# A change to a kernel

A Trainium2 kernel in raw Bass. Each change is traced through the code before it is run; then its result is given, and at the end why.

## The inputs

From the reference program:

~~~python
kernel_name = 'mk_decoder_preln_d4_seqx_r8_30cd80'
~~~

The reference program's inputs, by name, type and shape:

~~~text
x: float32 [8, 128, 256]
ctx_2048: float32 [8, 128, 256]
mask_BxS2_if1: int32 [8, 128]
mask_BxS2_bk0: bool [8, 128]
L0_attn_Wu: float32 [256, 256]
L0_attn_bu: float32 [256]
L0_attn_Wv: float32 [256, 256]
L0_attn_bv: float32 [256]
L0_attn_Wg1: float32 [64, 256]
L0_attn_bg1: float32 [64]
L0_attn_Wg2: float32 [256, 64]
L0_attn_bg2: float32 [256]
L0_attn_conv_w: float32 [256, 1, 3]
L0_attn_conv_b: float32 [256]
L0_xattn_w: float32 [256]
L0_xattn_u: float32 [256]
L0_ffn_router_w: float32 [32, 256]
L0_ffn_gate_w: float32 [32, 96, 256]
L0_ffn_up_w: float32 [32, 96, 256]
L0_ffn_down_w: float32 [32, 256, 96]
L1_attn_Wq: float32 [256, 256]
L1_attn_Wk: float32 [256, 64]
L1_attn_Wv: float32 [256, 64]
L1_attn_Wo: float32 [256, 256]
L1_xattn_wq: float32 [256, 2048]
L1_xattn_wk: float32 [256, 512]
L1_xattn_wv: float32 [256, 512]
L1_xattn_wo: float32 [2048, 256]
L1_xattn_wk_ctx: float32 [256, 512]
L1_xattn_wv_ctx: float32 [256, 512]
L1_xattn_q_norm_w: float32 [128]
L1_xattn_k_norm_w: float32 [128]
L1_ffn_gate_w: float32 [256, 8]
L1_ffn_gate_b: float32 [8]
L1_ffn_expert_w: float32 [8, 256, 256]
L1_ffn_expert_b: float32 [8, 256]
L2_attn_W_in: float32 [256, 1288]
L2_attn_conv_w: float32 [768, 4]
L2_attn_conv_b: float32 [768]
L2_attn_dt_bias: float32 [8]
L2_attn_A_log: float32 [8]
L2_attn_D_param: float32 [8]
L2_attn_norm_w: float32 [512]
L2_attn_W_out: float32 [512, 256]
L2_xattn_w_q: float32 [256, 256]
L2_xattn_w_k: float32 [64, 256]
L2_xattn_w_v: float32 [64, 256]
L2_xattn_w_o: float32 [256, 256]
L2_xattn_b_o: float32 [256]
L2_ffn_w_gate: float32 [1024, 256]
L2_ffn_w_up: float32 [1024, 256]
L2_ffn_w_down: float32 [256, 1024]
L3_attn_in_proj_w: float32 [2112, 256]
L3_attn_conv1d_weight: float32 [1536, 1, 4]
L3_attn_conv1d_bias: float32 [1536]
L3_attn_z_bias: float32 [512]
L3_attn_D: float32 [64]
L3_attn_out_proj_w: float32 [256, 512]
L3_ffn_Wr: float32 [16, 256]
L3_ffn_br: float32 [16]
L3_ffn_W1: float32 [1024, 256]
L3_ffn_W2: float32 [256, 1024]
~~~

## The kernel

This version passes the check below. Parts that the changes do not touch are left out, as marked.

~~~python
from contextlib import ExitStack
import numpy as np
import concourse.bass as bass
from concourse import mybir
P = 128
NB = 8
D = 256
N = NB * P
G = 512
BANKS = 8
NEG = -1e30
LOW, IMM = -3.0e38, -3.3e38
# ... lines 13 to 17 left out
CST = dict(ident=128, tri=128, strict=128, ones=128, causal=128, cos1=128, sin1=128,
# ... lines 19 to 26 left out
W_L1F = dict(gate=16, e=4096)
W_L2A = dict(inp=2 * 1288, out=1024)
W_L2X = dict(q=512, k=512, v=128, o=512)
W_L2F = dict(gate=2048, up=2048, down=2048)
# ... lines 31 to 55 left out
def plans():
# ... lines 57 to 59 left out
    guv = [[(k, rc, g) for g in range(2) for k in ("gate", "u", "v")] for rc in range(2)]
# ... lines 61 to 69 left out
    for m in range(CHUNKS):
        l += [(k, m, g) for g in range(2) for k in ("gate", "up")]
# ... lines 72 to 113 left out
    for what, b in quantised_order():
        if what == "in":
            l += [(k, b, h) for h in range(2) for k in ("gate", "up")]
# ... lines 117 to 207 left out
def build(nc, a, out):
    plan = plans()
    job_of, bank_of, use_of = banks(plan)
    with ExitStack() as ctx:
# ... lines 212 to 217 left out
        cst_t, vec_t = sb("cst", ncst), sb("vec", nvec)
# ... lines 219 to 228 left out
        PS = ctx.enter_context(nc.psum_tensor("PS", [P, BANKS * G], F32))
        def cst(name, p0=0, p1=P):
            return cst_t[p0:p1, slice(*cst_at[name])]
# ... lines 232 to 260 left out
            def next(self):
                self.taken += 1
                return self.taken
        act_to_pe, dve_to_pe = Handoff("act_to_pe"), Handoff("dve_to_pe")
        act_to_dve, dve_to_act = Handoff("act_to_dve"), Handoff("dve_to_act")
# ... lines 266 to 299 left out
        dve_step, dve_last = stepper("dve_own")
        act_step, act_last = stepper("act_own")
        def bank(j, rows=P, cols=G):
            return PS[0:rows, bank_of[j] * G:bank_of[j] * G + cols]
        def full(j):
            return bank_full[bank_of[j]], use_of[j] + 1
# ... lines 306 to 309 left out
        def r3(ap, b):
            return ap.rearrange("p (a b) -> p a b", b=b)
        def xt(c, lo, hi, T=None):
# ... lines 313 to 315 left out
        def W(arena, sizes, name, lo=0, hi=None, p1=P, base=0):
# ... lines 317 to 319 left out
        def wk(lo, n, p0=0, p1=P):
            return work[p0:p1, lo:lo + n]
        def wkb(lo, n, p0=0, p1=P):
# ... lines 323 to 509 left out
        def _(pool):
# ... lines 511 to 528 left out
            for part in range(3):
# ... lines 530 to 532 left out
                nc.gpsimd.tensor_copy(r3(pick[lo:lo + 32, :], 32), cst("ident", lo, lo + 32)[:, lo:lo + 32].unsqueeze(2).to_broadcast([32, 32, 32])).then_inc(pick_ready, 1)
# ... lines 534 to 573 left out
            def turn(q, cos, sin):
                h = lambda ap, lo: ap[lo:lo + 64]
                t = r3(pool_rot, P)
                bc = lambda ap, lo, n: ap[lo:lo + n, :].unsqueeze(1).to_broadcast([n, 4, P])
# ... lines 578 to 616 left out
            nc.gpsimd.tensor_copy(r3(decay_left(0, 8)[0:64, :], 64), cst("ident", 0, 64)[:, 0:64].unsqueeze(1).to_broadcast([64, 16, 64])).then_inc(decay_rows, 1)
            pool.wait_ge(decay_rows, 1)
            nc.gpsimd.tensor_scalar(decay_left(0, 8)[64:96, :].rearrange("p (u f z) -> p u f z", f=2, z=64),
                                    by_half.unsqueeze(1).unsqueeze(3).to_broadcast([32, 8, 2, 64]), -1.0, None, ALU.mult).then_inc(decay_rows, 1)
# ... lines 621 to 630 left out
            for i, n in enumerate(("gate", "up", "down")):
# ... lines 632 to 696 left out
            for slot in (0, 4):
                nc.gpsimd.tensor_copy(decay_right(slot, 4)[64:96, :].rearrange("p (u h z) -> p u h z", h=8, z=64),
                                      by_head.unsqueeze(1).unsqueeze(3).to_broadcast([32, 4, 8, 64])).then_inc(decay_rows, 1)
                pool.wait_ge(decay_rows, 3 + slot // 4)
            nc.gpsimd.tensor_copy(r3(by_channel, 8), identb[0:64, 0:64].unsqueeze(2).to_broadcast([64, 64, 8])).then_inc(by_channel_ready, 1)
            pool.wait_ge(steps_ready, 1)
            for g in range(2):
# ... lines 704 to 707 left out
                nc.gpsimd.tensor_tensor(r3(rx, 64), r3(rx, 64), vec("D3").unsqueeze(1).to_broadcast([P, 4, 64]), ALU.mult).then_inc(skip_rates, 1)
# ... lines 709 to 711 left out
                def scale_x(i):
                    for c in range(4):
                        x8 = l3a_x(i).rearrange("p (a c w) -> p a c w", c=4, w=32)[:, :, c, c * 8:c * 8 + 8]
                        by = lambda per_head: per_head[:, i * 64:(i + 1) * 64].rearrange("p (a c) -> p a c", c=4)[:, :, c].unsqueeze(2)
                        nc.gpsimd.tensor_tensor(l3a_xa(i).rearrange("p (a c w) -> p a c w", c=4, w=8)[:, :, c, :], x8[0:64],
                                                by(to_end).to_broadcast([64, 16, 8]), ALU.mult).then_inc(x_scaled, 1)
                        nc.gpsimd.tensor_tensor(wk(i * G, G).rearrange("p (a c w) -> p a c w", c=4, w=8)[:, :, c, :], x8,
                                                by(rx).to_broadcast([P, 16, 8]), ALU.mult).then_inc(x_scaled, 1)
                for i in range(3):
                    scale_x(i)
                for u in range(0, 32, 2):
# ... lines 723 to 728 left out
                    nc.gpsimd.tensor_tensor(r3(l3a_g(u), 64), r3(l3a_g(u), 64), shared.unsqueeze(1).to_broadcast([P, 8, 64]), ALU.mult).then_inc(even_scores, 1)
# ... lines 730 to 732 left out
        def _(pe):
# ... lines 734 to 787 left out
            def heads(layer, wo, pad):
                kbd = r3(wk(0, 8 * N), N)
                for key in heads_plan(SUMS_AT if layer == "l2x" else None):
# ... lines 791 to 798 left out
                    if key[0] == "s":
# ... lines 800 to 806 left out
                        for u, o in zip(units, os):
# ... lines 808 to 810 left out
                            else:
                                mm(r3(o, P), identb[:, :], pad[:, b * P:(b + 1) * P].unsqueeze(1).to_broadcast([P, 4, P]), True, False)
# ... lines 813 to 865 left out
            for rc in range(2):
# ... lines 867 to 869 left out
                for g in range(2):
                    o = begin("l0a", "gate", rc, g)
# ... lines 872 to 924 left out
            for m in range(CHUNKS + 1):
                if m < CHUNKS:
# ... lines 927 to 929 left out
                    for g in range(2):
                        for i, n in enumerate(("gate", "up")):
# ... lines 932 to 1165 left out
            for what, b in quantised_order():
                if what == "qt":
                    quantised_transposes("l2f", 1)
                if what == "in":
                    g, t = b // 4, b % 4 * P
                    for h in range(2):
                        for i, n in enumerate(("gate", "up")):
# ... lines 1173 to 1204 left out
            def running_sums():
                pe.wait_ge(steps_ready, 1)
                sums = [begin("l3a", "cum", half) for half in range(2)]
                for half, o in enumerate(sums):
                    lo = 64 * half
                    for b in range(NB):
                        ins = nc.tensor.matmul(o[0:64, b * 64:b * 64 + 64], wk(14336 + b * 64, 64, lo, lo + 64), cst("tri", lo, lo + 64)[:, lo:lo + 64],
# ... lines 1212 to 1383 left out
        def _(act):
# ... lines 1385 to 1411 left out
            for rc in range(2):
                if rc == 1:
                    evac("l0a", "ctx", CT, (0, 1))
                for g in range(2):
                    j = J("l0a", "gate", rc, g)
                    act.wait_ge(*full(j))
                    f(wk(1024 + rc * N + g * G, G), bank(j), ACT.Sigmoid, bias=vec("bg2", rc)).then_inc(*act_step(act_to_dve))
# ... lines 1419 to 1423 left out
            f(sm(140, 4), sm(128, 4), ACT.Exp).then_inc(*act_step(act_to_dve))
            for c in range(2):
                kp, ek, _, e = l0x_tiles(c)
                act.wait_ge(dve_to_act.sem, dve_to_act.next())
                f(ek, kp, ACT.Exp).then_inc(*act_step(act_to_dve))
                f(e, kp, ACT.Exp, bias=sm(134 + c, 1)).then_inc(*act_step(act_to_dve))
# ... lines 1430 to 1465 left out
            f(wk(4096, 256), wk(4096, 256), ACT.Exp).then_inc(*act_step(act_to_dve))
            for m in range(CHUNKS):
                for g in range(2):
                    j = J("l0f", "gate", m, g)
# ... lines 1470 to 1510 left out
            def heads(layer):
                for key in heads_plan(SUMS_AT if layer == "l2x" else None):
# ... lines 1513 to 1522 left out
                    if layer == "l2x" and key[0] == "s" and key[1] in (3, 9, 15):
# ... lines 1524 to 1527 left out
                        f(WB[:, 9216:9216 + 2048], W(WB, W_L2F, ("gate", "up", "down")[i]), ACT.Abs, accum_out=sm(128 + i, 1)).then_inc(weight_sums, 1)
# ... lines 1529 to 1565 left out
            for t in range(-4, 34):
                w, r = t // 4 + 1, t % 4
                if 0 <= t < 32:
                    for s_ in range(2):
# ... lines 1570 to 1573 left out
                        for i in range(2):
                            q = 2 * s_ + i
                            f(l1x_p(t)[:, q * D:(q + 1) * D], bank(j)[:, i * D:(i + 1) * D], ACT.Exp,
                              bias=sm(704 + (t % 4) * 16 + 4 + q, 1), scale=sm(640 + (t // 4 % 4) * 16 + r * 4 + q, 1),
                              accum_out=sm(704 + (t % 4) * 16 + 8 + q, 1)).then_inc(*act_step(*([act_to_dve] if i == 1 else [])))
                        act.wait_ge(*act_last())
                        act.sem_inc(bank_free[bank_of[j]], 1)
                if w < 8:
                    if r == 0:
# ... lines 1583 to 1589 left out
                        f(l1x_sq(0), bank(j), ACT.Square).then_inc(*act_step(act_to_dve if turned_by_dve(w, "k") else to_turn))
# ... lines 1591 to 1598 left out
                    for hh in queries_at(w, r):
# ... lines 1600 to 1604 left out
                        f(l1x_sq(1 + hh), bank(j), ACT.Square).then_inc(*act_step(act_to_dve if turned_by_dve(w, hh) else to_turn))
# ... lines 1606 to 1635 left out
            for n in range(32):
# ... lines 1637 to 1639 left out
                for i in range(2):
                    f(t[:, i * D:(i + 1) * D], t[:, i * D:(i + 1) * D], ACT.Relu,
                      scale=wk(5376, 64)[:, (2 * bp + i) * 8 + e:(2 * bp + i) * 8 + e + 1]).then_inc(*act_step(*([act_to_dve] if i else [])))
# ... lines 1643 to 1646 left out
            def own_tap(j, dst, tap, bias):
                act.wait_ge(*full(j))
                f(dst, bank(j), ACT.Identity, scale=tap, bias=bias).then_inc(*act_step(act_to_dve))
            def softplus(lo, n, rates=None):
# ... lines 1651 to 1655 left out
                if rates is not None:
                    f(sm(128, 8), rates, ACT.Exp).then_inc(*act_step(act_to_dve))
                f(wk(lo + n, n), wk(lo + n, n), ACT.Ln, bias=vec("one")).then_inc(*act_step(act_to_dve))
# ... lines 1659 to 1710 left out
            def gates(b):
                for h in range(2):
                    j = J("l2f", "gate", b, h)
# ... lines 1714 to 1718 left out
                    f(l2f_gate(b)[:, h * G:(h + 1) * G], bank(j), ACT.Silu, scale=sm(184 + b, 1)).then_inc(*act_step(act_to_dve))
# ... lines 1720 to 1758 left out
            act.wait_ge(hidden_scales.sem, 2)
            f(h4, h4, ACT.Identity, scale=sm(168 + 4, 1), bias=plus_magic).then_inc(*act_step())
            act.wait_ge(*act_last())
            f(wkb(14336, 8192)[:, 4 * 1024:5 * 1024], h4, ACT.Identity, bias=less_magic).then_inc(*act_step(whole_by_act))
            whole(5)
            hidden_evac(4)
            whole(6)
            whole(7)
            hidden_evac(6)
            def split_sums(part):
                for half in range(2):
                    j = J("l3a", "cum", half)
                    if part < 2:
                        act.wait_ge(cum_sums, 2 * part + half + 1)
                    else:
                        act.wait_ge(*full(j))
                    f(cum_part(part)[:, :, half, :], r3(bank(j, 64), 64), ACT.Copy, scale=-1.0).then_inc(cum_parts, 1)
                    if part == 2:
                        act.wait_ge(cum_parts, 5 + half)
                        act.sem_inc(bank_free[bank_of[j]], 1)
            def own(cc, g):
                own_tap(J("l3a", "c", cc, g), wk(cc * G, G), vec("cw3", cc * 4 + 3), vec("cb3", cc))
            def silu(cc):
                act.wait_ge(dve_to_act.sem, dve_to_act.next())
                t = wk(cc * G, G)
                f(t, t, ACT.Silu).then_inc(*act_step(*([act_to_pe] if cc in (3, 11) else [])))
            def gate(cc, g):
                j = J("l3a", "z", 4 * g + cc)
                act.wait_ge(*full(j))
                f(wk(8192 + cc * G, G), bank(j), ACT.Silu, bias=vec("z_bias", cc)).then_inc(*act_step(j))
            ln("l3a")
            softplus_in, softplus_out = wk(13312, 512), wk(13824, 512)
            act.wait_ge(dve_to_act.sem, dve_to_act.next())
            f(softplus_out, softplus_in, ACT.Abs).then_inc(*act_step())
            act.wait_ge(*act_last())
            f(softplus_out, softplus_out, ACT.Exp, scale=-1.0).then_inc(*act_step())
            act.wait_ge(*act_last())
            own(0, 0)
            f(softplus_out, softplus_out, ACT.Ln, bias=vec("one")).then_inc(*act_step(act_to_dve))
            for g in range(2):
                for cc in range(1 if g == 0 else 0, 5):
                    own(cc, g)
                if g == 0:
                    split_sums(0)
                own(5, g)
                if g == 0:
                    split_sums(1)
                own(6, g)
                if g == 0:
                    split_sums(2)
                own(7, g)
                if g:
                    act.wait_ge(*freed(J("l3a", "ya", 0, 7)))
                j = J("l3a", "ea", g)
                act.wait_ge(*full(j))
                f(to_end, bank(j, 64, 256), ACT.Exp).then_inc(*act_step(j))
                for half in range(2):
                    j = J("l3a", "eb", g, half)
                    act.wait_ge(*full(j))
                    f(from_half.rearrange("p (i c w) -> p c i w", i=4, c=4)[:, 2 * half:2 * half + 2], bank(j).rearrange("p (c i w) -> p c i w", c=2, i=4),
                      ACT.Exp, scale=-1.0).then_inc(*act_step(j))
                for cc in range(4):
                    silu(cc)
                own(8, g)
                silu(4)
                own(9, g)
                if g == 0:
                    act.wait_ge(windows_zero, 6)
                for i in range(4):
                    j = J("l3a", "x", 4 * g + i)
                    act.wait_ge(*full(j))
                    for c in range(4):
                        f(l3a_x(i).rearrange("p (a c w) -> p a c w", c=4, w=32)[:, :, c, c * 8:c * 8 + 8],
                          bank(j).rearrange("p (a c w) -> p a c w", c=4, w=8)[:, :, c, :], ACT.Copy).then_inc(*act_step(*([j] if c == 3 else [])))
                    act.wait_ge(*act_last())
                    act.sem_inc(windows_filled, 1)
                    if i % 2:
                        silu(5 + i // 2)
                        if i == 1:
                            own(10, g)
# ... lines 1839 to 1850 stand in the diff
                            act.wait_ge(*full(j))
                            if i >= 2:
                                act.wait_ge(*full(J("l3a", "ya", g, 2 * i - 3)))
                            f(r3(l3a_cbo(i, par), 64), r3(bank(j, 64), P)[:, :, 64:P], ACT.Copy).then_inc(*act_step(act_to_dve))
                    j = J("l3a", "seg", g, u)
                    act.wait_ge(*full(j))
                    if u % 2:
                        f(bank(j), bank(j), ACT.Exp).then_inc(*act_step(act_to_dve))
                        continue
                    if u >= 8:
                        act.wait_ge(*full(J("l3a", "ya", g, (u - 8) // 4)))
                        act.wait_ge(*full(J("l3a", "yb", g, (u - 8) // 4)))
                    elif g == 0 and u == 4:
                        for i in range(2):
                            act.wait_ge(cum_parked[i], 48)
                        act.wait_ge(late_parts, 48)
                    f(l3a_g(u), bank(j), ACT.Exp).then_inc(*act_step(j))
            ln("l3x")
            for g in range(2):
                act.wait_ge(dve_to_act.sem, dve_to_act.next())
                f(wk(g * G, G), wk(g * G, G), ACT.Exp, scale=1.0 / 16).then_inc(*act_step(act_to_dve))
                act.wait_ge(*act_last())
                act.sem_inc(act_to_pe.sem, act_to_pe.give())
            for g in range(2):
                j = J("l3x", "t", g)
                act.wait_ge(*full(j))
                f(wk(1024 + g * G, G), bank(j), ACT.Copy).then_inc(*act_step(j))
            for g in range(2):
                normalise(g)
                evac("l3f", "ln", XT, (0,), (g,))
            evac_logits("l3f", "r")
            act.wait_ge(dve_to_act.sem, dve_to_act.next())
            f(wk(4096, 128), wk(4096, 128), ACT.Exp).then_inc(*act_step(act_to_dve))
            for k, (m, g) in enumerate(hidden_order()):
                j = J("l3f", "h", m, g)
                act.wait_ge(*full(j))
                f(wk(m * N + g * G, G), bank(j), ACT.Gelu).then_inc(*act_step(act_to_dve))
                act.wait_ge(*act_last())
                act.sem_inc(bank_free[bank_of[j]], 1)
                if k == 5:
                    j = J("l3f", "mt")
                    act.wait_ge(*full(j))
                    f(wkb(8256, 1024, 0, 16), bank(j, 16).bitcast(BF16), ACT.Copy).then_inc(*act_step(j))
        @block.vector
        def _(dve):
            v = nc.vector
            J = lambda *k: job_of[k]
            def stats(*blocks):
                dve.wait_ge(*dve_last())
                for b in blocks:
                    v.bn_stats(sm(b * 6, 6), X[:, b * D:(b + 1) * D]).then_inc(*dve_step())
                dve.wait_ge(*dve_last())
                for b in blocks:
                    v.bn_aggr(sm(64 + b * 2, 2), sm(b * 6, 6)).then_inc(*dve_step(*([dve_to_pool] if b % 4 == 3 else [])))
            def roots(g, *to):
                mean = r3(sm(64 + 8 * g, 8), 2)[:, :, 0]
                dve.wait_ge(pool_to_dve.sem, pool_to_dve.next())
                v.scalar_tensor_tensor(sm(80 + 4 * g, 4), mean, -1.0, sm(88 + 4 * g, 4), ALU.mult, ALU.mult).then_inc(*dve_step(*to))
            def normalise(b, *to):
                v.tensor_scalar(XN[:, b * D:(b + 1) * D], X[:, b * D:(b + 1) * D],
                                sm(64 + 2 * b, 1), sm(88 + b, 1), ALU.subtract, ALU.mult).then_inc(*dve_step(*to))
            def normalise_half(g):
                roots(g, dve_to_act)
                normalise(4 * g, dve_to_pe)
                normalise(4 * g + 2, dve_to_pe)
            def evac_half(layer, g):
                j = J(layer, "ln", g, 1)
                dve.wait_ge(*full(j))
                v.tensor_copy(xt(1, g * G, (g + 1) * G), bank(j)).then_inc(*dve_step(j))
            def ln(layer):
                for g in range(2):
                    normalise_half(g)
                for g in range(2):
                    evac_half(layer, g)
                dve.wait_ge(*dve_last())
            def residual(layer):
                for bp in range(4):
                    j = J(layer, "o", bp)
                    dve.wait_ge(*full(j))
                    x2 = X[:, bp * G:(bp + 1) * G]
# ... lines 1931 to 1972 left out
            for rc in range(2):
                for g in range(2):
                    gt = wk(1024 + rc * N + g * G, G)
                    ug, vg, cs = wk(3072, G), wk(3584, G), wk(4096, G)
                    dve.wait_ge(act_to_dve.sem, act_to_dve.next())
# ... lines 1978 to 2002 left out
            for c in range(2):
                kp, _, _, _ = l0x_tiles(c)
                v.scalar_tensor_tensor(b3(kp), sm(160, P).unsqueeze(1).to_broadcast([P, NB, P]), sm(132 + c, 1),
                                       b3(xt(c, 0, N)), ALU.mult, ALU.add).then_inc(*dve_step(dve_to_act))
            dve.wait_ge(act_to_dve.sem, act_to_dve.next())
# ... lines 2008 to 2010 left out
            for c in range(2):
# ... lines 2012 to 2015 left out
                dve.wait_ge(act_to_dve.sem, act_to_dve.next())
# ... lines 2017 to 2023 left out
                dve.wait_ge(act_to_dve.sem, act_to_dve.next())
# ... lines 2025 to 2048 left out
            def softmax_top(j, n, k, wt, bias=None):
# ... lines 2050 to 2053 left out
                v.tensor_tensor(r3(lg, n), r3(bank(j, P, NB * n), n),
                                sm(96, NB).unsqueeze(2).to_broadcast([P, NB, n]), ALU.subtract).then_inc(*dve_step(dve_to_act))
# ... lines 2056 to 2058 left out
                dve.wait_ge(act_to_dve.sem, act_to_dve.next())
# ... lines 2060 to 2078 left out
            v.tensor_tensor(r3(wt, NE), r3(wt, NE), sm(104, NB).unsqueeze(2).to_broadcast([P, NB, NE]), ALU.mult).then_inc(*dve_step())
# ... lines 2080 to 2088 left out
            for m in range(CHUNKS):
# ... lines 2090 to 2092 left out
                for g in range(2):
                    lo = g * G
                    dve.wait_ge(*freed(J("l0f", "gate", m, g)))
# ... lines 2096 to 2152 left out
            def products(b):
                for h in range(2):
                    dve.wait_ge(act_to_dve.sem, act_to_dve.next())
                    dve.sem_inc(bank_free[bank_of[J("l2f", "gate", b, h)]], 1)
# ... lines 2157 to 2176 left out
            def inverse_of(x):
# ... lines 2178 to 2185 left out
                v.tensor_copy(r3(inverse_spread(x), 8), inverse.unsqueeze(2).to_broadcast([P, 16, 8])).then_inc(inverse_sums, 1)
# ... lines 2187 to 2255 left out
            tb = lambda ap: ap.unsqueeze(1).to_broadcast([P, 4, P])
            for g in range(2):
# ... lines 2258 to 2260 left out
                v.tensor_tensor(r3(l1a_k(g), P), r3(bank(j, 64), P), cst("cos1", 0, 64).unsqueeze(1).to_broadcast([64, 4, P]), ALU.mult).then_inc(*dve_step())
                v.tensor_tensor(r3(t[0:64, :], P), r3(bank(j)[64:128, :], P), cst("sin1", 64, 128).unsqueeze(1).to_broadcast([64, 4, P]), ALU.mult).then_inc(*dve_step(j))
# ... lines 2263 to 2286 left out
            def rotate(q, cos, sin):
                h = lambda ap, lo: ap[lo:lo + 64]
                t = r3(rot, P)
                bc = lambda ap, lo: ap[lo:lo + 64, :].unsqueeze(1).to_broadcast([64, 4, P])
# ... lines 2291 to 2297 left out
            def first_turn(r):
                kk = l1x_k(0, 1)
                if r == 0:
                    dve.wait_ge(act_to_dve.sem, act_to_dve.next())
                    rotate(kk, kcos, ksin)
                    for hh in range(2):
                        dve.wait_ge(act_to_dve.sem, act_to_dve.next())
# ... lines 2305 to 2312 left out
            for t in range(-3, 36):
# ... lines 2314 to 2336 left out
                if 0 <= t < 32:
                    dve.wait_ge(act_to_dve.sem, act_to_dve.next())
                    dve.wait_ge(act_to_dve.sem, act_to_dve.next())
# ... lines 2340 to 2358 left out
            v.tensor_tensor(r3(vals, width)[:, :, 0:8], r3(bank(j, P, 256), 32)[:, :, 0:8],
                            vec("gate_b").unsqueeze(1).to_broadcast([P, NB, 8]), ALU.add).then_inc(*dve_step(j))
# ... lines 2361 to 2365 left out
            for n in range(32 + 2):
                if n < 32:
# ... lines 2368 to 2370 left out
                    v.tensor_tensor(r3(wk((n % 4) * G, G), D), r3(bank(j), D),
                                    expert_b[:, e * D:(e + 1) * D].unsqueeze(1).to_broadcast([P, 2, D]), ALU.add).then_inc(*dve_step(dve_to_act))
# ... lines 2373 to 2376 left out
                if n >= 2:
                    m = n - 2
                    bp = m // 16 * 2 + m % 2
                    dve.wait_ge(act_to_dve.sem, act_to_dve.next())
# ... lines 2381 to 2393 left out
            def conv(j, dst, taps):
                dve.wait_ge(*full(j))
                dve.wait_ge(act_to_dve.sem, act_to_dve.next())
# ... lines 2397 to 2402 left out
            b8 = lambda ap, m: ap.unsqueeze(2).to_broadcast([P, ap.shape[1], m])
# ... lines 2404 to 2406 left out
            for g in range(2):
                for cc in range(6):
                    if (g, cc) == (1, 2):
                        j = J("l2a", "rt")
                        dve.wait_ge(*full(j))
                        v.tensor_tensor(r3(raw, 8), r3(bank(j, P, 256), 32)[:, :, 24:32], vec("dt_bias").unsqueeze(1).to_broadcast([P, NB, 8]), ALU.add).then_inc(*dve_step(j))
# ... lines 2413 to 2420 left out
            for what in ("rates", "logarithm"):
                dve.wait_ge(act_to_dve.sem, act_to_dve.next())
            v.scalar_tensor_tensor(dt, raw, 0.0, wk(14400, 64), ALU.max, ALU.add).then_inc(*dve_step())
            dve.wait_ge(*dve_last())
            v.scalar_tensor_tensor(r3(am, 8), r3(dt, 8), -1.0, sm(128, 8).unsqueeze(1).to_broadcast([P, NB, 8]), ALU.mult, ALU.mult).then_inc(*dve_step())
            dve.wait_ge(*dve_last())
            for b in range(NB + 5):
                if b < NB:
                    if b >= 2:
                        dve.wait_ge(*full(J("l2a", "seg", b - 2, 1)))
                    v.tensor_tensor(r3(XN[:, (b % 2) * 1024:(b % 2 + 1) * 1024], P), b8(am[:, b * 8:(b + 1) * 8], P),
                                    cst("tri").unsqueeze(1).to_broadcast([P, 8, P]), ALU.mult).then_inc(*dve_step(decay_steps))
                if 1 <= b <= NB:
# ... lines 2434 to 2440 left out
                    v.tensor_tensor(cbm, bank(j, P, P), cst("tri"), ALU.mult).then_inc(*dve_step(j))
# ... lines 2442 to 2447 left out
                    v.tensor_tensor(r3(e_, P), r3(e_, P), cbm.unsqueeze(1).to_broadcast([P, 8, P]), ALU.mult).then_inc(*dve_step(decayed_scores))
# ... lines 2449 to 2466 left out
            v.tensor_tensor(r3(X[:, :], D), r3(X[:, :], D), vec("b_o").unsqueeze(1).to_broadcast([P, NB, D]), ALU.add).then_inc(*dve_step())
            dve.wait_ge(*dve_last())
            for g in range(2):
                j = J("l2x", "mask", g)
                dve.wait_ge(*full(j))
                v.tensor_tensor(r3(masks[:, g * G:(g + 1) * G], P), r3(bank(j), P), cst("causal").unsqueeze(1).to_broadcast([P, 4, P]),
# ... lines 2473 to 2481 left out
                maxima(b)
            products(4)
            hidden_factors(0)
            products(5)
            maxima(4)
            products(6)
            maxima(5)
            products(7)
            maxima(6)
            maxima(7)
            hidden_evac(1)
            scaled_residual("l2f", 0, 200)
            hidden_factors(1)
            hidden_evac(3)
            scaled_residual("l2f", 1, 200)
            scaled_residual("l2f", 2, 200)
            scaled_residual("l2f", 3, 200)
            hidden_evac(5)
            scaled_residual("l2f", 4, 200)
            hidden_evac(7)
            for b in range(5, NB):
                scaled_residual("l2f", b, 200)
            dve.wait_ge(*dve_last())
            ln("l3a")
            raw, dt, rx = wk(13312, 512), wk(14336, 512), wk(14848, 512)
            def later_tokens(slot):
                v.tensor_scalar(r3(decay_right(slot, 4)[0:64, :], 64), cst("strict", 0, 64)[:, 0:64].unsqueeze(1).to_broadcast([64, 32, 64]),
                                NEG, None, ALU.mult).then_inc(masked_rows, 1)
            later_tokens(0)
            j = J("l3a", "dt")
            dve.wait_ge(*full(j))
            v.tensor_copy(raw, bank(j)).then_inc(*dve_step(dve_to_act))
            dve.wait_ge(*dve_last())
            dve.sem_inc(bank_free[bank_of[j]], 1)
            dve.wait_ge(*dve_last())
            later_tokens(4)
            conv(J("l3a", "c", 0, 0), wk(0, G), ("cw3", 0))
            dve.wait_ge(act_to_dve.sem, act_to_dve.next())
            v.scalar_tensor_tensor(rx, raw, 0.0, wk(13824, 512), ALU.max, ALU.add).then_inc(*dve_step())
            dve.wait_ge(*dve_last())
            v.tensor_scalar(dt, rx, -1.0, None, ALU.mult).then_inc(*dve_step())
            dve.wait_ge(*dve_last())
            dve.sem_inc(steps_ready, 1)
            for g in range(2):
                def inverse_steps(half):
                    lo = 256 * half
                    v.reciprocal(rx[:, lo:lo + 256], rx[:, lo:lo + 256]).then_inc(steps_inverse, 1)
                for cc in range(1 if g == 0 else 2, 12):
                    conv(J("l3a", "c", cc, g), wk(cc * G, G), ("cw3", cc * 4))
                    if (g, cc) == (0, 6):
                        inverse_steps(0)
                def scores(u):
                    j = J("l3a", "seg", g, u)
                    dve.wait_ge(act_to_dve.sem, act_to_dve.next())
                    if u >= 8:
                        dve.wait_ge(*full(J("l3a", "ya", g, (u - 8) // 4)))
                        dve.wait_ge(*full(J("l3a", "yb", g, (u - 8) // 4)))
                    if (g, u) == (0, 5):
                        for i in range(2):
                            dve.wait_ge(cum_parked[i], 48)
                        dve.wait_ge(late_parts, 48)
                    cbm = l3a_cbm(u // 8, u % 2)[:, (u % 8 // 2) * 64:(u % 8 // 2 + 1) * 64]
                    v.tensor_tensor(r3(l3a_g(u), 64), r3(bank(j), 64), cbm.unsqueeze(1).to_broadcast([P, 8, 64]), ALU.mult).then_inc(*dve_step(j))
                def outp(b):
                    j = J("l3a", "o", b)
                    dve.wait_ge(*full(j))
                    x1 = X[:, b * D:(b + 1) * D]
                    v.tensor_tensor(x1, bank(j, P, D), x1, ALU.add).then_inc(*dve_step(j))
                    stats(b)
                def gated(t):
                    q = t // 2 - 2
                    i, c2 = q // 2, 2 * (q % 2)
                    yz = r3(wk(17408 + (i % 2) * G + c2 * P, 2 * P), P)
                    z = wk(8192 + c2 * G, 2 * G).rearrange("p (c t) -> p c t", c=2)[:, :, i * P:(i + 1) * P]
                    far = wk(16896 + (q % 2) * P, P)
                    j, j2 = J("l3a", "ya", g, q), J("l3a", "yb", g, q)
                    dve.wait_ge(*full(j))
                    dve.wait_ge(*full(j2))
                    if q == 0:
                        dve.wait_ge(*freed(J("l3a", "z", 4 * g + 3)))
# ... lines 2562 to 2570 stand in the diff
                        gated(t)
                    if t >= 8 and t % 4 == 0:
                        outp(4 * g + t // 4 - 2)
                    if t < 16:
                        i = (t + 1) // 4
# ... lines 2576 to 2588 stand in the diff
                        if masked:
                            dve.wait_ge(*dve_last())
                    if t % 4 == 2 and 4 <= t < 20:
                        gated(t)
                    if t < 16:
                        scores(2 * t + 1)
                    if (g, t) == (0, 17):
                        inverse_steps(1)
                    if g == 0 and t in (16, 17):
                        conv(J("l3a", "c", t - 16, 1), wk((t - 16) * G, G), ("cw3", (t - 16) * 4))
                outp(4 * g + 3)
                dve.wait_ge(*dve_last())
            ln("l3x")
            for g in range(2):
                j = J("l3x", "s", g)
                dve.wait_ge(*full(j))
                v.tensor_reduce(sm(128 + 4 * g, 4), r3(bank(j), P), AX.X, ALU.max).then_inc(*dve_step())
                dve.wait_ge(*dve_last())
                v.tensor_tensor(r3(wk(g * G, G), P), r3(bank(j), P), b8(sm(128 + 4 * g, 4), P), ALU.subtract).then_inc(*dve_step(dve_to_act))
                dve.wait_ge(*dve_last())
                dve.sem_inc(bank_free[bank_of[j]], 1)
            j = J("l3x", "val")
            dve.wait_ge(*full(j))
            v.tensor_copy(sm(136, 8), bank(j, P, 8)).then_inc(*dve_step(j))
            for g in range(2):
                dve.wait_ge(act_to_dve.sem, act_to_dve.next())
                v.tensor_reduce(sm(144 + 4 * g, 4), r3(wk(g * G, G), P), AX.X, ALU.add).then_inc(*dve_step())
                dve.wait_ge(*dve_last())
            v.reciprocal(sm(144, 8), sm(144, 8)).then_inc(*dve_step())
            dve.wait_ge(*dve_last())
            v.tensor_tensor(sm(144, 8), sm(144, 8), sm(136, 8), ALU.mult).then_inc(*dve_step())
            dve.wait_ge(*dve_last())
            for bp in range(4):
                j = J("l3x", "o", bp)
                dve.wait_ge(*full(j))
                for i in range(2):
                    b = 2 * bp + i
                    x1 = X[:, b * D:(b + 1) * D]
                    v.scalar_tensor_tensor(x1, bank(j)[:, i * D:(i + 1) * D], sm(144 + b, 1), x1, ALU.mult, ALU.add).then_inc(*dve_step(*([j] if i else [])))
                stats(2 * bp, 2 * bp + 1)
                if bp == 2:
                    normalise_half(0)
            evac_half("l3f", 0)
            normalise_half(1)
            evac_half("l3f", 1)
            j = J("l3f", "rt")
            dve.wait_ge(*full(j))
            lg = wk(4096, 128)
            v.tensor_tensor(r3(lg, 16), r3(bank(j, P, 256), 32)[:, :, 0:16], vec("br").unsqueeze(1).to_broadcast([P, NB, 16]), ALU.add).then_inc(*dve_step(j))
            dve.wait_ge(*dve_last())
            v.tensor_reduce(sm(128, 8), r3(lg, 16), AX.X, ALU.max).then_inc(*dve_step())
            dve.wait_ge(*dve_last())
            v.tensor_tensor(r3(lg, 16), r3(lg, 16), b8(sm(128, 8), 16), ALU.subtract).then_inc(*dve_step(dve_to_act))
            dve.wait_ge(*dve_last())
            dve.wait_ge(act_to_dve.sem, act_to_dve.next())
            width = 16 + 4
            vals = wk(4608, NB * width)
            v.memset(vals, LOW).then_inc(*dve_step())
            dve.wait_ge(*dve_last())
            v.tensor_copy(r3(vals, width)[:, :, 0:16], r3(lg, 16)).then_inc(*dve_step())
            dve.wait_ge(*dve_last())
            topk(vals, 16, 4, width, wk(5120, 64), wk(5184, 64))
            v.tensor_copy(r3(wkb(8768, 1024, 0, 16), 64), cst("ident", 0, 16)[:, 0:16].unsqueeze(2).to_broadcast([16, 16, 64])).then_inc(*dve_step())
            v.tensor_scalar(r3(wkb(8192, 128), 16), r3(vals, width)[:, :, 0:16], IMM, None, ALU.is_equal).then_inc(*dve_step(dve_to_pe))
            dve.wait_ge(*dve_last())
            for m, g in hidden_order():
                dve.wait_ge(act_to_dve.sem, act_to_dve.next())
                j = J("l3f", "m", m, g)
                dve.wait_ge(*full(j))
                t = wk(m * N + g * G, G)
                v.tensor_tensor(t, bank(j), t, ALU.mult).then_inc(*dve_step(j))
            for bp in range(4):
                j = J("l3f", "o", bp)
                dve.wait_ge(*full(j))
                x2 = X[:, bp * G:(bp + 1) * G]
                v.tensor_tensor(x2, bank(j), x2, ALU.add).then_inc(x_final, 1)
def _cols(w):
    w = np.asarray(w)
    if w.shape[0] < P:
        w = np.concatenate([w, np.zeros((P - w.shape[0], w.shape[1]), w.dtype)])
# ... lines 2669 to 2674 left out
def _constants():
# ... lines 2676 to 2678 left out
    c["tri"] = (i[:, None] <= i[None, :]) * 1.0
# ... lines 2680 to 2746 left out
~~~

## The check

Each version is built for the chip and then run in the instruction-level simulator with its race detector on. The run must end, and the outputs must be finite and agree with the reference within bounds. A version can fail by a data race, a semaphore race, a deadlock, NaN or inf, wrong values, a read of memory that it has not written, or a refusal by the build. The simulator fills memory that was never written with NaN and refuses most reads of bytes that still belong to an earlier tile.

## Change 1, to the kernel above

~~~diff
--- before.py
+++ after.py
@@ -1839,12 +1839,13 @@
                 silu(7)
                 gate(0, g)
                 own(11, g)
-                for cc in range(8, 11):
+                for cc in range(8, 12):
                     silu(cc)
-                    gate(cc - 7, g)
-                silu(11)
+                    if cc < 10:
+                        gate(cc - 7, g)
+                gate(3, g)
                 for u in range(32):
-                    if u == 1 or u % 8 == 6 and u < 30:
+                    if u == 0 or u % 8 == 6 and u < 30:
                         i = (u + 2) // 8
                         for par in range(2):
                             j = J("l3a", "cb", g, i, par)
@@ -2562,9 +2563,10 @@
                         dve.wait_ge(*freed(J("l3a", "eb", g, 1)))
                     v.tensor_tensor(far, bank(j)[:, P:2 * P], from_half[:, i * 256 + c2 * 64:i * 256 + c2 * 64 + P], ALU.mult).then_inc(*dve_step())
                     dve.wait_ge(*dve_last())
-                    v.tensor_tensor(r3(far, 64), r3(bank(j2, P, P), 64), r3(far, 64), ALU.add).then_inc(*dve_step(j2))
+                    late = bank(j2, P, P)
+                    v.tensor_tensor(r3(late, 64), r3(late, 64), r3(far, 64), ALU.add).then_inc(*dve_step())
                     dve.wait_ge(*dve_last())
-                    v.tensor_tensor(yz[:, :, 64:P], r3(far, 64), z[:, :, 64:P], ALU.mult).then_inc(*dve_step())
+                    v.tensor_tensor(yz[:, :, 64:P], r3(late, 64), z[:, :, 64:P], ALU.mult).then_inc(*dve_step(j2))
                     v.tensor_tensor(yz[:, :, 0:64], r3(bank(j, P, P), 64), z[:, :, 0:64], ALU.mult).then_inc(*dve_step(j))
                 for t in range(20):
                     if t % 4 == 0 and 4 <= t < 20:
@@ -2576,13 +2578,15 @@
                         masked = t == 0 or t % 4 == 3 and t < 15
                         for par in range(2 if masked else 0):
                             j = J("l3a", "cb", g, i, par)
-                            dve.wait_ge(act_to_dve.sem, act_to_dve.next())
+                            dve.wait_ge(*full(j))
                             if par == 0 and i > 1:
                                 dve.wait_ge(even_scores, 16 * g + 4 * i - 4)
                             dve.wait_ge(*dve_last())
-                            for lo in (0, 64):
+                            for lo in (64, 0):
+                                if lo == 0:
+                                    dve.wait_ge(act_to_dve.sem, act_to_dve.next())
                                 v.tensor_tensor(r3(l3a_cbm(i, par)[lo:lo + 64, :], 64), r3(bank(j)[lo:lo + 64, :], P)[:, :, lo:lo + 64],
-                                                cst("tri", lo, lo + 64)[:, lo:lo + 64].unsqueeze(1).to_broadcast([64, 4, 64]), ALU.mult).then_inc(*dve_step(*([j] if lo else [])))
+                                                cst("tri", lo, lo + 64)[:, lo:lo + 64].unsqueeze(1).to_broadcast([64, 4, 64]), ALU.mult).then_inc(*dve_step(*([] if lo else [j])))
                             if par == 0:
                                 dve.wait_ge(*dve_last())
                                 dve.sem_inc(even_masks, 1)
~~~

### Trace

1. Hunks in order.
   - ACT loop: `silu(8..11)` with `gate(1)`, `gate(2)` in between, and `gate(3, g)` moved behind `silu(11)`. Touches z bank `4g+3`, `wk(8192 + 3*G)`, `act_to_pe`, `dve_to_act`.
   - ACT `u == 1` becomes `u == 0`: copies of `cb` banks into `l3a_cbo(0, par)`, `act_to_dve`.
   - DVE `gated`: the sum goes in place into yb's PSUM bank. `bank_free` of `j2` moves to the multiply into `yz`.
   - DVE masks: `full(j)` comes first, half 64 before half 0, with the `act_to_dve` wait between them. The bank release moves to half 0.

2. ACT silus and gates. The old order is silu 8, gate 1, silu 9, gate 2, silu 10, gate 3, silu 11. The new one is silu 8, gate 1, silu 9, gate 2, silu 10, silu 11, gate 3. For cc = 8 and 9, `cc < 10` calls gates 1 and 2; 10 and 11 call none. Each gate still runs once. Silus take `dve_to_act.next()` in the same order, so each matches the same conv.

3. Can `gate(3)` be late for a reader? `gated` reads z after `dve.wait_ge(*freed(J("l3a", "z", 4 * g + 3)))` at q = 0, and that count comes from `act_step(j)` of `gate(3)`. Gates 0 to 2 sit earlier in ACT's strict FIFO. The wait closes the read for all q.

4. Can the later `gate(3)` hang? ACT now waits for conv 11 before it frees the z bank. Conv 11 needs `full` of c 11 and own(11). `own(11, g)` precedes the loop, so c 11 is already full when ACT reaches it. DVE's conv has no printed wait on z, and its only z wait is in `gated`, after all convs of this g. PE may hold a later job back on that bank, but conv 11 does not depend on that job. No cycle appears.

5. Handoffs to DVE in the u loop. Old: u=0 none; u=1 gives cb0 par 0, par 1, then seg 1. New: u=0 gives par 0, par 1; u=1 gives seg 1. The index `(u + 2) // 8` is 0 for u = 0. Middle: u=6 gives i=1, after seg 5 and before seg 7. Last: u=22 gives i=3; u=30 is excluded. DVE takes at t=0 par 0, par 1, `scores(1)`; at t=3 par 0, par 1, `scores(7)`; at t=11, i=3, likewise before `scores(23)`. The `next()` sequence pairs exactly.

6. Can the copy at u=0 hang? ACT now needs both `cb` jobs full before it evacuates seg 0. If PE needed seg 0's bank back before it issued cb 0, this would stop. PE's order and the bank table are left out. There are 8 banks, and the early need is two cb banks beside seg 0 and seg 1; a cycle would require seg 0's bank to be reused before the first cb job. The printed lines do not decide it, so a small risk stays.

7. Does the earlier write of `l3a_cbo(0, par)` overtake a PE read of the previous g? At g=1 ACT already passed `freed(J("l3a", "ya", 0, 7))`. DVE frees that ya only after waiting on full ya and full yb of q=7, so PE's reads for g=0 are over. At i >= 2 the wait on `ya` remains. WAR is covered.

8. Masks: concurrent accesses. ACT reads `bank(j, 64)`, partitions 0 to 63, quadrants 0 and 1. DVE's early instruction reads `bank(j)[64:128, :]`, quadrants 2 and 3. Is that a bank conflict? The Trainium skill's PSUM page says two engines collide per bank × quadrant and that different quadrants of one bank measured clean. DVE's half 0 touches quadrants 0 and 1, and before it stands `dve.wait_ge(act_to_dve.sem, act_to_dve.next())`, which ACT's copy satisfies. Both the early and late reads are separated from ACT by quadrant or by wait.

9. Masks: PE against the readers. Half 64 now relies on `dve.wait_ge(*full(j))`, which is the matmul's own completion. Release comes on half 0, the last DVE read, which is after ACT's copy. Half 64 is earlier on the same in-order engine. A PE job that reuses the bank therefore follows all three reads. A PE consumer of `cbo` that relied on this release still finds ACT's copy behind it.

10. Masks: destination `l3a_cbm`. The early half no longer waits for ACT. Its pool readers of even u are held by `even_scores` at `16 * g + 4 * i - 4`: i=2, g=0 gives 4 (u 0, 2, 4, 6), i=3 gives 8, and g=1, i=2 gives 20. Odd readers are DVE's own `scores`, closed by `dve_last`. For g=1, i=0, the last `gated` of g=0 waited on full yb and ya of q=7, which PE forms from the scores, so the pool is past them. The placement of `l3a_cbm` is left out. An alias with something ACT reads in that short window cannot be excluded, but full cb 0 already implies ACT got through the silus that feed it.

11. Legality of the masks: the inputs are one PSUM and one SBUF operand, both from partition 64 or both from 0. Shapes are [64, 4, 64] on every side. `even_masks` is still given after both halves of par 0, behind `dve_last`.

12. `gated`, in place. The add reads `late` in PSUM and `far` in SBUF, so one PSUM tensor input, and writes fp32 PSUM, a legal 4-byte write. Output and input patterns are identical, [P, 2, 64], so elements are read before they are replaced. `far` was written by the preceding multiply, and `dve.wait_ge(*dve_last())` stands between.

13. The multiply then reads `late` after another `dve_last`, with z from SBUF, shape [P, 2, 64] as in `yz[:, :, 64:P]`. Is the bank still owned? The add now uses `dve_step()` and only the multiply carries `j2`, so PE cannot overwrite before the final read. PE finished with it by `full(*j2)`. No ACT line reads yb's bank.

14. Does `yz` lose an ordering? Its late half used to raise the own count and now raises `bank_free` of j2; the early half follows with `j` in both versions. A PE reader waiting on ya's release gets both by DVE's in-order queue. A later `dve_last` concerns the last step, which is unchanged. The `far` slot is re-used at q+2, after the add's completion was waited for. The j2 bank is released one instruction later, with no wait on PE in between, so no cycle arises.

15. Values: sum, mask and product are algebraically the same. PSUM fp32 holds what `far` held, or more. No unwritten bytes are read, because `late` covers the same columns that were read before.

16. Weighing. No certain fault was found. The riskiest new access is DVE's half-64 read of the cb bank while ACT may read it, closed by the separate quadrants and by the wait before half 0. What remains is PE's unseen order for cb 0 against seg 0 (a hang), and a checker coarser than bank × quadrant (a race). The forecast is that the version should pass.

Verdict before the run: it passes the check (chance of passing: 80 in 100).

### Result

The version passed the check.

## Why change 1 passed

A near version failed with a data race:

~~~text
PsumBankConflict: PSUM bank conflict (core 0): DVE READ(PS) and the earlier Activation READ(PS) both use PSUM bank 7, partitions 0-31, and nothing orders them: the earlier instruction is Activation instruction #1479 and engine DVE is only synchronized with Activation instructions through #1477.
Prior Instruction I-12078 : ACT Activation wait:S[bank_full7]>=137 out=[dt.float32@WB_set+10272:[[12288, 64], [1, 256]]] in=[dt.float32@PS_set+3648:[[4096, 64], [128, 4], [1, 64]], 0, 1, 0] func=ActivationFunctionType.Copy  update:S[act_to_dve]++1
[cut]
~~~

From that version to this one:

~~~diff
--- before.py
+++ after.py
@@ -2583,9 +2583,9 @@
                                 dve.wait_ge(even_scores, 16 * g + 4 * i - 4)
                             dve.wait_ge(*dve_last())
-                            for lo in (0, 64):
-                                if lo:
+                            for lo in (64, 0):
+                                if lo == 0:
                                     dve.wait_ge(act_to_dve.sem, act_to_dve.next())
                                 v.tensor_tensor(r3(l3a_cbm(i, par)[lo:lo + 64, :], 64), r3(bank(j)[lo:lo + 64, :], P)[:, :, lo:lo + 64],
-                                                cst("tri", lo, lo + 64)[:, lo:lo + 64].unsqueeze(1).to_broadcast([64, 4, 64]), ALU.mult).then_inc(*dve_step(*([j] if lo else [])))
+                                                cst("tri", lo, lo + 64)[:, lo:lo + 64].unsqueeze(1).to_broadcast([64, 4, 64]), ALU.mult).then_inc(*dve_step(*([] if lo else [j])))
                             if par == 0:
                                 dve.wait_ge(*dve_last())
~~~

The riskiest place is the mask loop, where DVE now starts on the `cb` bank after `dve.wait_ge(*full(j))`, possibly while ACT's `cbo` copy is still reading the same bank. ACT reads `bank(j, 64)`, partitions 0 to 63. DVE's first multiply takes `lo = 64`, partitions 64 to 127, so the two share no 32-partition quadrant. Before `lo = 0`, which does share them, stands `dve.wait_ge(act_to_dve.sem, act_to_dve.next())`, raised by the copy.

The near version ran `lo = 0` first and waited only `if lo:`. Its message names a DVE read and Activation #1479, both on bank 7, partitions 0-31, with DVE synchronized only through #1477. The Activation operand, `PS_set+3648` with 64 partitions and `[128, 4], [1, 64]`, matches `r3(bank(j, 64), P)[:, :, 64:P]`, since 3648 = 7 × 512 + 64. The DVE instruction is cut from the text; it is likely the `lo = 0` multiply.

The deciding rule, two engines per bank × quadrant with reads against reads included, is in the Trainium skill's page on PSUM, and the message reports the same kind of pair.

The other edits hold too. `late` is freed only by the multiply that last reads it. ACT's handoffs for `cb` 0 still come before that of seg 1, as DVE takes them.

The trace in hindsight. The forecast was right. Step 8 decided it, with the quadrant split and the wait before half 0; step 9 adds the release on the last read. Step 6 left PE's order of `cb` 0 against seg 0 open, since those lines are left out; the simulator pass settles it against a hang there. The doubt in step 16 about a checker coarser than bank × quadrant is also settled: the near message is worded by partitions 0-31, and the split version passed. Step 10 rested on a guess about the placement of `l3a_cbm` and about which silus feed `cb` 0. Step 14 rested on the left-out body of `stepper`. Behaviour on the chip was not run.

To carry over. When a wait moves between two half reads of one PSUM bank, list the partitions that the other engine touches, and check that the half issued before the wait shares no 32-partition quadrant with them, even where both engines only read.
